# A change to a kernel

A Trainium2 kernel in Tile for eight cores. Each change is traced through the code before it is run; then its result is given, and at the end why.

## The inputs

From the reference program:

~~~python
kernel_name = 'mk_sandwich_d1_jaxref_r4_2db92d'
_drawn_inputs = setup_float32
def setup_float32(seed: int=0):
    np.random.seed(seed)
    _w = jnp.asarray
    def _L0_attn_setup():
        import jax, jax.numpy as jnp
        import numpy as np
        DIM = 256
        EPS = 1e-05
        def _layernorm(x, w, b):
            mu = jnp.mean(x, axis=-1, keepdims=True)
            var = jnp.mean(jnp.square(x - mu), axis=-1, keepdims=True)
            return (x - mu) * jax.lax.rsqrt(var + EPS) * w + b
        key = jax.random.key(0)
        ks = jax.random.split(key, 7)
        C = DIM
        x = jax.random.normal(ks[0], (4, 1024, C), dtype=jnp.float32)
        norm_w = jnp.ones((C,), dtype=jnp.float32)
        norm_b = jnp.zeros((C,), dtype=jnp.float32)
        s = 1.0 / np.sqrt(C)
        qkv_w = jax.random.uniform(ks[1], (3 * C, C), dtype=jnp.float32, minval=-s, maxval=s)
        qkv_b = jax.random.uniform(ks[2], (3 * C,), dtype=jnp.float32, minval=-s, maxval=s)
        proj_w = jax.random.uniform(ks[3], (C, C), dtype=jnp.float32, minval=-s, maxval=s)
        proj_b = jax.random.uniform(ks[4], (C,), dtype=jnp.float32, minval=-s, maxval=s)
        return {'x': x, 'norm_w': norm_w, 'norm_b': norm_b, 'qkv_w': qkv_w, 'qkv_b': qkv_b, 'proj_w': proj_w, 'proj_b': proj_b}
    _L0_attn_in = _L0_attn_setup()
    def _L0_ffn_setup():
        import jax, jax.numpy as jnp
        import numpy as np
        B, M, D = (4, 512, 256)
        N, P = (64, 32)
        key = jax.random.key(0)
        k1, k2, k3, k4 = jax.random.split(key, 4)
        x = jax.random.normal(k1, (B, M, D), dtype=jnp.float32)
        phi = jax.random.normal(k2, (D, N, P), dtype=jnp.float32) * (1.0 / np.sqrt(D))
        W = jax.random.normal(k3, (N, D, D), dtype=jnp.float32) * (1.0 / np.sqrt(D))
        b = jax.random.normal(k4, (N, D), dtype=jnp.float32) * 0.01
        return {'x': x, 'phi': phi, 'W': W, 'b': b}
    _L0_ffn_in = _L0_ffn_setup()
    _d = {'L0_attn_x': _L0_attn_in['x'], 'L0_attn_norm_w': _L0_attn_in['norm_w'], 'L0_attn_norm_b': _L0_attn_in['norm_b'], 'L0_attn_qkv_w': _L0_attn_in['qkv_w'], 'L0_attn_qkv_b': _L0_attn_in['qkv_b'], 'L0_attn_proj_w': _L0_attn_in['proj_w'], 'L0_attn_proj_b': _L0_attn_in['proj_b'], 'L0_ffn_phi': _L0_ffn_in['phi'], 'L0_ffn_W': _L0_ffn_in['W'], 'L0_ffn_b': _L0_ffn_in['b']}
    _x0 = _d['L0_attn_x']
    _d['L0_attn_x'] = jax.random.normal(jax.random.fold_in(jax.random.key(0), 1), (2, 2048, 256), dtype=_x0.dtype)
    del _x0
    return _d
def setup_float32(seed=0):
    import zlib
    import numpy as np
    out = dict(_drawn_inputs(seed))
    spreads = {'L0_attn_norm_w': (1.0, 0.2), 'L0_attn_norm_b': (0.0, 0.1)}
    factors = {'L0_attn_proj_b': 8.0, 'L0_ffn_b': 8.0}
    for name, (base, spread) in spreads.items():
        noise = np.random.default_rng([zlib.crc32(name.encode()), seed]).standard_normal(out[name].shape)
        drawn = base * np.exp(spread * noise) if base else spread * noise
        out[name] = jnp.asarray(drawn.astype(out[name].dtype))
    for name, factor in factors.items():
        out[name] = (out[name] * factor).astype(out[name].dtype)
    return out
def setup_inputs():
    return {k: jnp.asarray(v).astype(jnp.bfloat16) for k, v in setup_float32(0).items()}
~~~

## The kernel

This version passes the check below.

~~~python
from contextlib import ExitStack
from concourse import bass, mybir
from concourse.replica_groups import get_cc_xor_peer_info
GROUPS = [list(range(8))]
EPS = 1e-5
LIMIT = (24.0 / 16.0) ** 2
def input_shard_spec():
    cores = ("core_a", "core_b", "hbm")
    return {
        "L0_attn_x": (None, cores, None),
        "L0_ffn_W": (cores, None, None),
        "L0_ffn_b": (cores, None),
    }
def kernel(tc, ins, outs):
    nc = tc.nc
    bf = mybir.dt.bfloat16
    f32 = mybir.dt.float32
    A = mybir.ActivationFunctionType
    O = mybir.AluOpType
    E = mybir.EngineType
    x_d = ins["L0_attn_x"]
    out = outs[0]
    V, S_, G, P = nc.vector, nc.scalar, nc.gpsimd, nc.tensor
    with ExitStack() as es:
        cp = es.enter_context(tc.sbuf_pool(name="cp", bufs=1))
        wp = es.enter_context(tc.sbuf_pool(name="wp", bufs=2))
        psum = es.enter_context(tc.tile_pool(name="psum", bufs=1, space=bass.MemoryType.PSUM))
        turns = {"a": 0, "b": 0, "y": 0}
        def ps(tag, shape, name, dt=None):
            n = {"a": 2, "b": 3, "y": 1}[tag]
            i = turns[tag] % n
            turns[tag] += 1
            return psum.tile(shape, dt or f32, name=name, tag=f"{tag}{i}")
        def T(name, shape, dt=bf):
            return cp.tile(shape, dt, name=name)
        es.enter_context(tc.manual_schedule(engines={E.PE, E.DVE, E.Activation, E.SP, E.Pool}))
        x = T("x", [128, 4, 256])
        nc.sync.dma_start(out=x[:, 0:2, :], in_=x_d[0].rearrange("(j p) f -> p j f", p=128))
        nc.scalar.dma_start(out=x[:, 2:4, :], in_=x_d[1].rearrange("(j p) f -> p j f", p=128))
        qkv = T("qkv", [128, 6, 256])
        qkv_d = ins["L0_attn_qkv_w"].rearrange("(t p) c -> p t c", p=128)
        w_bc = T("w_bc", [128, 256])
        b_bc = T("b_bc", [128, 256])
        nc.sync.dma_start(out=b_bc[:], in_=ins["L0_attn_norm_b"][:].unsqueeze(0).to_broadcast([128, 256]))
        nc.sync.dma_start(out=qkv[:, 4:6, :], in_=qkv_d[:, 4:6, :])
        nc.sync.dma_start(out=w_bc[:], in_=ins["L0_attn_norm_w"][:].unsqueeze(0).to_broadcast([128, 256]))
        nc.sync.dma_start(out=qkv[:, 0:4, :], in_=qkv_d[:, 0:4, :])
        pw = T("pw", [128, 2, 256])
        nc.sync.dma_start(out=pw[:], in_=ins["L0_attn_proj_w"].rearrange("(t p) c -> p t c", p=128))
        qbias = T("qbias", [128, 6])
        nc.sync.dma_start(out=qbias[:], in_=ins["L0_attn_qkv_b"].rearrange("(t p) -> p t", p=128))
        pbz = T("pbz", [128, 256])
        G.memset(pbz[:], 0.0)
        nc.sync.dma_start(out=pbz[127:128, :], in_=ins["L0_attn_proj_b"][:].unsqueeze(0))
        phi = [T(f"phi{k}", [128, 2048]) for k in range(2)]
        phi_d = ins["L0_ffn_phi"].rearrange("(k p) n q -> p k (n q)", p=128)
        W = [T(f"W{k}", [128, 4, 2, 256]) for k in range(2)]
        W_d = ins["L0_ffn_W"].rearrange("n (k p) e -> p n k e", p=128)
        yb = T("yb", [128, 2, 256])
        zero = T("zero", [128, 512])
        V.memset(zero[:], 0.0)
        epst = T("epst", [128, 1], f32)
        V.memset(epst[:], EPS)
        warm = T("warm", [128, 1], f32)
        S_.activation(warm[:], epst[:], A.Sqrt)
        ident = T("ident", [128, 128])
        nident = T("nident", [128, 128])
        for tile_, val in ((ident, 1.0), (nident, -1.0)):
            G.memset(tile_[:], 0.0)
            G.affine_select(out=tile_[:], in_=tile_[:], pattern=[[-1, 128]], base=0,
                            channel_multiplier=1, compare_op=O.not_equal, fill=val)
        fin = [T(f"fin{t}", [128, 8, 256]) for t in range(4)]
        V.memset(fin[0][:, 1:8, :], 0.0)
        V.memset(fin[1][:, 1:8, :], 0.0)
        ones = T("ones", [128, 1])
        V.memset(ones[:], 1.0)
        gs = [T(f"gs{b}", [128, 8, 64]) for b in range(2)]
        gr = [T(f"gr{b}", [128, 8, 64]) for b in range(2)]
        tsb = T("tsb", [64, 256])
        tall = T("tall", [128, 4, 256])
        sls = [T(f"sls{g}", [128, 8, 256]) for g in range(4)]
        slr = [T(f"slr{g}", [128, 8, 256]) for g in range(4)]
        ysb = [T(f"ysb{q}", [128, 2, 256]) for q in range(2)]
        ey = [T(f"ey{q}", [128, 8, 2, 258]) for q in range(2)]
        for q in range(2):
            G.memset(ey[q][:, :, :, 256:258], 1.0)
        so = [g[:] for g in gr] + [tall[:]] + [s[:] for s in slr] + [e[:] for e in ey] + [f[:] for f in fin]
        cc = es.enter_context(tc.collective(replica_groups=GROUPS, shared_outs=so, sems=13))
        sems = cc.sems
        def dummy(n):
            wps = ps("y", [128, 512], "wps")
            for i in range(n):
                P.matmul(wps[:], lhsT=zero[:, 0:128], rhs=zero[:], start=i == 0, stop=i == n - 1)
        st = T("st", [128, 4, 6], f32)
        mv = T("mv", [128, 4, 2], f32)
        vv = T("vv", [128, 4], f32)
        rsq = T("rsq", [128, 4], f32)
        xm = [T(f"xm{t}", [128, 256]) for t in range(4)]
        ru = [T(f"ru{t}", [128, 256]) for t in range(4)]
        dummy(9)
        for t in range(4):
            V.bn_stats(out=st[:, t, :], in_=x[:, t, :])
        for t in range(4):
            V.bn_aggr(out=mv[:, t, :], in_=st[:, t, :])
        V.tensor_scalar(out=vv[:], in0=mv[:, :, 1], scalar1=1.0 + EPS, scalar2=EPS * EPS, op0=O.mult, op1=O.add)
        V.reciprocal(out=rsq[:], in_=vv[:])
        for t in range(4):
            S_.activation(xm[t][:, 255:256], vv[:, t:t + 1], A.Sqrt)
        def center(t):
            V.tensor_scalar(out=xm[t][:, 0:255], in0=x[:, t, 0:255], scalar1=mv[:, t, 0:1], scalar2=None, op0=O.subtract)
        center(0)
        center(1)
        S_.activation(ru[0][:], xm[0][:], A.Identity, scale=rsq[:, 0:1])
        V.tensor_scalar(out=ru[1][:], in0=xm[1][:], scalar1=rsq[:, 1:2], scalar2=None, op0=O.mult)
        center(2)
        center(3)
        S_.activation(ru[2][:], xm[2][:], A.Identity, scale=rsq[:, 2:3])
        V.tensor_scalar(out=ru[3][:], in0=xm[3][:], scalar1=rsq[:, 3:4], scalar2=None, op0=O.mult)
        gp = []
        for h in range(2):
            tt = (2 * h, 2 * h + 1)
            g_ = ps("a", [128, 2, 256], "gp")
            gp.append(g_)
            for kc in range(2):
                for j in range(2):
                    P.matmul(g_[:, kc, :], lhsT=xm[tt[j]][:, kc * 128:kc * 128 + 128], rhs=ru[tt[j]][:],
                             start=j == 0, stop=j == 1)
        def gs_evac(b):
            S_.copy(out=gs[b][:].rearrange("p s (k j) -> p k s j", k=4),
                    in_=gp[b][:].rearrange("p k (c s j) -> p (k c) s j", c=2, s=8))
            inc = cc.remote_dma_broadcast_einops(gr[b][:], gs[b][:], remote_sem=sems[b], rearrange="R p S f -> S p R f")
            cc.wait_inc(sems[b], inc, acquire=[gr[b][:]])
        junk = T("junk", [128, 6, 256])
        cb = T("cb", [128, 6], f32)
        s255 = T("s255", [128, 6], f32)
        qw = T("qw", [128, 6, 256])
        wt = T("wt", [128, 6, 256])
        for o in (4, 5, 0, 1, 2, 3):
            G.tensor_tensor(out=junk[:, o, :], in0=qkv[:, o, :], in1=b_bc[:], op=O.mult)
        def cbsum(o):
            S_.activation(junk[:, o, :], junk[:, o, :], A.Identity, accum_out=cb[:, o:o + 1])
        def fold_w(a, b):
            V.tensor_tensor(out=qw[:, a:b, :], in0=qkv[:, a:b, :], in1=w_bc[:].unsqueeze(1).to_broadcast([128, b - a, 256]), op=O.mult)
        def fold_s(a, b):
            V.tensor_copy(out=s255[:, a:b], in_=qw[:, a:b, 255])
        def fold_x(a, b):
            for o in range(a, b):
                V.tensor_scalar(out=wt[:, o, 0:255], in0=qw[:, o, 0:255], scalar1=s255[:, o:o + 1], scalar2=None, op0=O.subtract)
        def col255(a, b):
            V.tensor_tensor(out=wt[:, a:b, 255], in0=cb[:, a:b], in1=qbias[:, a:b], op=O.add)
        ve = T("ve", [128, 4], f32)
        rho = T("rho", [128, 4], f32)
        rq = T("rq", [128, 4], f32)
        evv = T("evv", [128, 4], f32)
        diag = [T(f"diag{t}", [128, 128]) for t in range(4)]
        xc = [T(f"xc{t}", [128, 256]) for t in range(4)]
        pwT = T("pwT", [128, 2, 256])
        xmT = T("xmT", [128, 2, 512])
        Am = T("Am", [128, 2, 256])
        Qm = T("Qm", [128, 2, 256])
        ptp = ps("b", [128, 2, 256], "ptp", bf)
        utp = ps("b", [128, 2, 512], "utp", bf)
        gsum = T("gsum", [128, 2, 2, 32])
        g4 = [T(f"g4{b}", [128, 4, 64]) for b in range(2)]
        def gtree(b, k):
            if k == 0:
                V.tensor_tensor(out=g4[b][:], in0=gr[b][:, 0:4, :], in1=gr[b][:, 4:8, :], op=O.add)
            elif k == 1:
                V.tensor_tensor(out=g4[b][:, 0:2, :], in0=g4[b][:, 0:2, :], in1=g4[b][:, 2:4, :], op=O.add)
            else:
                V.tensor_tensor(out=gsum[:, :, b, :], in0=g4[b][:, 0, :].rearrange("p (k j) -> p k j", k=2),
                                in1=g4[b][:, 1, :].rearrange("p (k j) -> p k j", k=2), op=O.add)
        for oc in range(2):
            for ec in range(2):
                P.transpose(ptp[:, oc, ec * 128:ec * 128 + 128], pw[:, ec, oc * 128:oc * 128 + 128], ident[:])
        for kc in range(2):
            for t in range(4):
                P.transpose(utp[:, kc, t * 128:t * 128 + 128], xm[t][:, kc * 128:kc * 128 + 128], ident[:])
        fold_w(4, 6)
        V.tensor_scalar(out=ve[:], in0=mv[:, :, 1], scalar1=EPS, scalar2=None, op0=O.add)
        fold_s(4, 6)
        V.reciprocal(out=rq[:], in_=ve[:])
        gs_evac(0)
        gs_evac(1)
        fold_x(4, 6)
        cbsum(4)
        cbsum(5)
        V.tensor_copy(out=pwT[:], in_=ptp[:])
        V.tensor_tensor(out=rq[:], in0=rq[:], in1=vv[:], op=O.mult)
        S_.activation(rho[:], rq[:], A.Sqrt)
        for t in range(4):
            G.tensor_tensor(out=diag[t][:], in0=ident[:], in1=rho[:, t:t + 1].to_broadcast([128, 128]), op=O.mult)
        fold_w(0, 4)
        col255(4, 6)
        qp = ps("b", [128, 2, 256], "qp")
        for ic in range(2):
            for oc in range(2):
                P.matmul(qp[:, ic, :], lhsT=wt[:, 4 + oc, ic * 128:ic * 128 + 128], rhs=pwT[:, oc, :],
                         start=oc == 0, stop=oc == 1)
        S_.copy(out=xmT[:, 1, :], in_=utp[:, 1, :])
        cbsum(0)
        S_.copy(out=Qm[:], in_=qp[:])
        for o in range(1, 4):
            cbsum(o)
        S_.copy(out=xmT[:, 0, :], in_=utp[:, 0, :])
        nc.sync.dma_start(out=phi[0][:], in_=phi_d[:, 0, :])
        V.tensor_copy(out=phi[1][0:1, 0:1], in_=gs[1][0:1, 0, 0:1])
        nc.sync.dma_start(out=phi[1][:], in_=phi_d[:, 1, :])
        fold_s(0, 4)
        gtree(0, 0)
        fold_x(0, 1)
        gtree(0, 1)
        fold_x(1, 2)
        gtree(0, 2)
        gtree(1, 0)
        fold_x(2, 3)
        gtree(1, 1)
        fold_x(3, 4)
        gtree(1, 2)
        dummy(3)
        ops = {}
        for j in range(2):
            op_ = ps("a", [128, 2, 512], "op")
            for b in range(2):
                t = 2 * b + j
                ops[t] = op_[:, b, 0:256]
                P.matmul(ops[t], lhsT=diag[t][:], rhs=x[:, t, :], start=True, stop=False)
                P.matmul(ops[t], lhsT=xmT[:, 1, t * 128:t * 128 + 128], rhs=pbz[:], start=False, stop=False)
        tp = ps("b", [64, 256], "tp")
        for kc in range(2):
            P.matmul(tp[:], lhsT=gsum[:, kc].rearrange("p b j -> p (b j)"), rhs=Qm[:, kc, :], start=kc == 0, stop=kc == 1)
        col255(0, 4)
        V.tensor_copy(out=tsb[:], in_=tp[:])
        inc = 0
        for i in range(4):
            inc += cc.remote_dma_broadcast_einops(tall[:, i, :], tsb[16 * i:16 * i + 16, :], remote_sem=sems[2],
                                                  repeat="R p e -> S (R p) e")
        cc.wait_inc(sems[2], inc, acquire=[tall[:]])
        ap_ = ps("b", [128, 2, 256], "ap")
        for ic in range(2):
            for oc in range(2):
                P.matmul(ap_[:, ic, :], lhsT=wt[:, oc, ic * 128:ic * 128 + 128], rhs=wt[:, 2 + oc, :],
                         start=oc == 0, stop=oc == 1)
        S_.mul(out=Am[:], in_=ap_[:], mul=1.0 / 16.0)
        V.tensor_scalar(out=evv[:], in0=vv[:], scalar1=EPS, scalar2=None, op0=O.mult)
        for t in range(4):
            V.tensor_scalar(out=xc[t][:], in0=x[:, t, :], scalar1=mv[:, t, 0:1], scalar2=None, op0=O.subtract)
        sqp = [T(f"sqp{k}", [128, 2048]) for k in range(2)]
        for h in range(4):
            c = slice(512 * h, 512 * h + 512)
            G.tensor_tensor(out=sqp[1][:, c], in0=phi[1][:, c], in1=phi[1][:, c], op=O.mult)
        for t in range(2, 4):
            G.memset(fin[t][:, 1:8, :], 0.0)
        dummy(2)
        rps = [ps("b", [128, 512], f"rp{j}") for j in range(2)]
        Rm = [T(f"Rm{j}", [128, 512]) for j in range(2)]
        for jc in range(2):
            for ic in (1, 0):
                P.matmul(rps[jc][:], lhsT=Am[:, ic, jc * 128:jc * 128 + 128], rhs=xmT[:, ic, :], start=ic == 1, stop=ic == 0)
        S_.activation(sqp[0][:, 0:1024], phi[0][:, 0:1024], A.Square)
        S_.copy(out=Rm[0][:], in_=rps[0][:])
        V.tensor_copy(out=Rm[1][:], in_=rps[1][:])
        for k in range(2):
            V.tensor_copy(out=W[k][0:1, 0, 0, 0:1], in_=tsb[0:1, 0:1])
            nc.sync.dma_start(out=W[k][:], in_=W_d[:, 4 * k:4 * k + 4])
        for i in range(4):
            nc.sync.dma_start(out=yb[32 * i:32 * i + 32, :, :],
                              in_=ins["L0_ffn_b"][i::4, :].unsqueeze(0).to_broadcast([32, 2, 256]))
        def pair(ap, j):
            return ap.rearrange("p (b j) -> p j b", j=2)[:, j]
        x1 = [T(f"x1{t}", [128, 256]) for t in range(4)]
        z = [T(f"z{t}", [128, 256]) for t in range(4)]
        ac = [T(f"ac{t}", [128, 256]) for t in range(4)]
        junk3 = T("junk3", [128, 256])
        st2 = [T(f"st2{t}", [128, 6], f32) for t in range(4)]
        mv2 = [T(f"mv2{j}", [128, 2, 2], f32) for j in range(2)]
        small = {n: [T(f"{n}{j}", [128, 2], f32) for j in range(2)]
                 for n in ("v2", "rc2", "r2", "nma", "q", "qq", "lo", "cov", "v3", "sd3", "r3", "r23")}
        v2, rc2, r2, nma, q_, qq, lo, cov, v3, sdx, r3, r23 = small.values()
        dg3 = [T(f"dg3{t}", [128, 128]) for t in range(4)]
        dg23 = [T(f"dg23{t}", [128, 128]) for t in range(4)]
        zT = T("zT", [128, 2, 512])
        zd = [T(f"zd{j}", [128, 2, 128]) for j in range(2)]
        for t in (0, 2, 1, 3):
            for kc in range(2):
                P.matmul(ops[t], lhsT=Rm[kc][:, t * 128:t * 128 + 128], rhs=tall[:, 2 * (t // 2) + kc, :], start=False, stop=kc == 1)
        def stats2(j, b):
            V.bn_stats(out=st2[2 * b + j][:], in_=ops[2 * b + j])
        def cross(j, b):
            t = 2 * b + j
            V.scalar_tensor_tensor(out=junk3[:], in0=ops[t], scalar=2.0 / 256.0, in1=xc[t][:], op0=O.mult, op1=O.mult,
                                   accum_out=cov[j][:, b:b + 1])
        def aggr2(j, b):
            V.bn_aggr(out=mv2[j][:, b, :], in_=st2[2 * b + j][:])
        def var2(j):
            V.tensor_tensor(out=v2[j][:], in0=mv2[j][:, :, 1], in1=pair(evv[:], j), op=O.add)
            V.tensor_scalar(out=nma[j][:], in0=mv2[j][:, :, 0], scalar1=-1.0, scalar2=None, op0=O.mult)
            V.reciprocal(out=rc2[j][:], in_=v2[j][:])
            S_.activation(r2[j][:], rc2[j][:], A.Sqrt)
        def q2(j):
            V.tensor_tensor(out=q_[j][:], in0=mv2[j][:, :, 1], in1=rc2[j][:], op=O.mult)
        def q3(j):
            V.tensor_tensor(out=qq[j][:], in0=q_[j][:], in1=pair(ve[:], j), op=O.add)
        def q4(j):
            V.tensor_scalar(out=lo[j][:], in0=qq[j][:], scalar1=-1.0, scalar2=EPS, op0=O.mult, op1=O.add)
        def centered(j, b):
            S_.activation(ac[2 * b + j][:], ops[2 * b + j], A.Identity, bias=nma[j][:, b:b + 1])
        def var3(j):
            for b in range(2):
                c = slice(b, b + 1)
                V.scalar_tensor_tensor(out=v3[j][:, c], in0=cov[j][:, c], scalar=r2[j][:, c], in1=lo[j][:, c], op0=O.mult, op1=O.max)
            for b in range(2):
                c = slice(b, b + 1)
                S_.activation(sdx[j][:, c], v3[j][:, c], A.Sqrt, bias=qq[j][:, c])
        def rstd3(j):
            V.reciprocal(out=r3[j][:], in_=sdx[j][:])
            for b in range(2):
                S_.activation(dg3[2 * b + j][:], (ident, nident)[b][:], A.Identity, scale=r3[j][:, b:b + 1])
            V.tensor_tensor(out=r23[j][:], in0=r2[j][:], in1=r3[j][:], op=O.mult)
            for b in range(2):
                V.tensor_scalar(out=dg23[2 * b + j][:], in0=(ident, nident)[b][:], scalar1=r23[j][:, b:b + 1], scalar2=None, op0=O.mult)
        def zdiff(j):
            zdp = ps("b", [128, 2, 128], "zdp")
            for kc in range(2):
                c = slice(kc * 128, kc * 128 + 128)
                for i, (a_, d_) in enumerate(((xc, dg3), (ac, dg23))):
                    for b in range(2):
                        P.matmul(zdp[:, kc, :], lhsT=a_[2 * b + j][:, c], rhs=d_[2 * b + j][:], start=i + b == 0, stop=i + b == 2)
            S_.copy(out=zd[j][:], in_=zdp[:])
        def x1_mm(t):
            b, j = divmod(t, 2)
            V.scalar_tensor_tensor(out=x1[t][:], in0=ac[t][:], scalar=r2[j][:, b:b + 1], in1=x[:, t, :], op0=O.mult, op1=O.add)
        def z_mm(t):
            b, j = divmod(t, 2)
            V.tensor_scalar(out=z[t][:], in0=x1[t][:], scalar1=mv[:, t, 0:1], scalar2=r3[j][:, b:b + 1], op0=O.subtract, op1=O.mult)
        stats2(0, 0)
        stats2(0, 1)
        aggr2(0, 0)
        cross(0, 0)
        aggr2(0, 1)
        var2(0)
        centered(0, 0)
        centered(0, 1)
        cross(0, 1)
        q2(0)
        stats2(1, 0)
        q3(0)
        q4(0)
        var3(0)
        stats2(1, 1)
        rstd3(0)
        dummy(8)
        zdiff(0)
        aggr2(1, 0)
        aggr2(1, 1)
        cross(1, 0)
        var2(1)
        centered(1, 0)
        centered(1, 1)
        cross(1, 1)
        q2(1)
        x1_mm(0)
        q3(1)
        q4(1)
        var3(1)
        x1_mm(2)
        rstd3(1)
        S_.activation(warm[:], epst[:], A.Exp)
        S_.activation(sqp[0][:, 1024:2048], phi[0][:, 1024:2048], A.Square)
        phv = [p_[:].rearrange("p (s g f) -> p g s f", s=8, g=4) for p_ in phi]
        S = T("S", [128, 4], f32)
        def colsum():
            sp = ps("b", [128, 4], "sp")
            for b in range(2):
                for dc in range(2):
                    for j in range(2):
                        P.matmul(sp[:, 2 * b + dc:2 * b + dc + 1], lhsT=z[2 * b + j][:, dc * 128:dc * 128 + 128], rhs=ones[:],
                                 start=j == 0, stop=j == 1)
            V.tensor_scalar(out=S[:], in0=sp[:], scalar1=0.5, scalar2=None, op0=O.mult)
        th = [[T(f"th{j}{h}", [128, 2, 512]) for h in range(2)] for j in range(2)]
        def dmm(h, j):
            dp = ps("a", [128, 2, 512], "dp")
            for i in range(2):
                for kc in range(2):
                    P.matmul(dp[:, i, :], lhsT=zd[j][:, kc, :], rhs=phv[kc][:, 2 * h + i], start=kc == 0, stop=kc == 1)
            S_.activation(th[j][h][:], dp[:], A.Tanh, scale=0.5)
        def smm(g, b, dc):
            i = 2 * b + dc
            slp = ps("b", [128, 512], "slp")
            for j in range(2):
                P.matmul(slp[:], lhsT=z[2 * b + j][:, dc * 128:dc * 128 + 128], rhs=th[j][g // 2][:, g % 2, :], start=j == 0, stop=j == 1)
            dst = sls[g][:, :, i * 64:i * 64 + 64]
            src = slp[:].rearrange("p (s f) -> p s f", s=8)
            sg = 0.5 if b == 0 else -0.5
            if dc == 0:
                V.tensor_scalar(out=dst, in0=src, scalar1=sg, scalar2=S[:, i:i + 1], op0=O.mult, op1=O.add)
            else:
                S_.activation(dst, src, A.Identity, scale=sg, bias=S[:, i:i + 1])
        def ssend(g):
            inc = cc.remote_dma_broadcast_einops(slr[g][:], sls[g][:], remote_sem=sems[3 + g], rearrange="R p S f -> S p R f")
            cc.wait_inc(sems[3 + g], inc, acquire=[slr[g][:]])
        s4 = [T(f"s4{g}", [128, 4, 256]) for g in range(4)]
        ss = [T(f"ss{g}", [128, 256]) for g in range(4)]
        def slsum(g, k):
            if k == 0:
                V.tensor_tensor(out=s4[g][:], in0=slr[g][:, 0:4, :], in1=slr[g][:, 4:8, :], op=O.add)
            elif k == 1:
                V.tensor_tensor(out=s4[g][:, 0:2, :], in0=s4[g][:, 0:2, :], in1=s4[g][:, 2:4, :], op=O.add)
            else:
                V.tensor_tensor(out=ss[g][:], in0=s4[g][:, 0, :], in1=s4[g][:, 1, :], op=O.add)
        def ymm(q):
            yp = ps("y", [128, 2, 256], "yp")
            for b in range(2):
                for dc in range(2):
                    for i in range(4):
                        g = 2 * q + i // 2
                        h = i % 2
                        c0 = (2 * b + dc) * 64 + h * 32
                        n = 2 * g + h
                        P.matmul(yp[32 * i:32 * i + 32, b, :], lhsT=ss[g][:, c0:c0 + 32], rhs=W[n // 4][:, n % 4, dc, :],
                                 start=dc == 0, stop=dc == 1, tile_position=(0, 32 * i))
            V.tensor_tensor(out=ysb[q][:], in0=yp[:], in1=yb[:, q, :].unsqueeze(1).to_broadcast([128, 2, 256]), op=O.add)
            inc = cc.remote_dma_broadcast_einops(ey[q][:, :, :, 0:256], ysb[q][:], remote_sem=sems[7 + q], repeat="R p b e -> S p R b e")
            cc.wait_inc(sems[7 + q], inc, acquire=[ey[q][:]])
        PT = [T(f"PT{k}", [128, 2, 512]) for k in range(8)]
        def lT(k):
            lp = ps("a", [128, 2, 512], "lp")
            for h in range(2):
                blk = 2 * k + h
                for kc in range(2):
                    P.matmul(lp[:, h, :], lhsT=phi[kc][:, blk * 128:blk * 128 + 128], rhs=zT[:, kc, :], start=kc == 0, stop=kc == 1)
            S_.activation(PT[k][:], lp[:], A.Exp)
        dmm(0, 0)
        dmm(1, 0)
        zdiff(1)
        for t in (1, 3):
            x1_mm(t)
        for t in range(4):
            z_mm(t)
        dmm(0, 1)
        dmm(1, 1)
        colsum()
        ztp = ps("b", [128, 2, 512], "ztp", bf)
        for t in range(4):
            for kc in range(2):
                P.transpose(ztp[:, kc, t * 128:t * 128 + 128], z[t][:, kc * 128:kc * 128 + 128], ident[:])
        V.tensor_copy(out=zT[:], in_=ztp[:])
        nrm = ps("b", [128, 16], "nrm")
        for blk in range(16):
            for k in range(2):
                P.matmul(nrm[:, blk:blk + 1], lhsT=sqp[k][:, blk * 128:blk * 128 + 128], rhs=ones[:], start=k == 0, stop=k == 1)
        nmax = T("nmax", [128, 1])
        V.tensor_reduce(out=nmax[:], in_=nrm[:], op=O.max, axis=mybir.AxisListType.X)
        order = ((0, 0), (0, 1), (1, 0), (1, 1))
        for g in range(2):
            for bd in order:
                smm(g, *bd)
            ssend(g)
            if g == 0:
                nrow = ps("y", [1, 128], "nrow")
                P.matmul(nrow[:], lhsT=nmax[:], rhs=ident[:], start=True, stop=True)
                ntop = T("ntop", [1, 1], f32)
                flag = T("flag", [1, 1], mybir.dt.int32)
                V.tensor_reduce(out=ntop[:], in_=nrow[:], op=O.max, axis=mybir.AxisListType.X)
                V.tensor_scalar(out=flag[:], in0=ntop[:], scalar1=LIMIT, scalar2=None, op0=O.is_gt)
        for t in range(2, 4):
            V.tensor_copy(out=fin[t][0:1, 0, 0:1], in_=fin[t][0:1, 1, 0:1])
        smm(2, 0, 0)
        smm(2, 0, 1)
        smm(2, 1, 0)
        slsum(0, 0)
        smm(2, 1, 1)
        ssend(2)
        smm(3, 0, 0)
        slsum(0, 1)
        smm(3, 0, 1)
        smm(3, 1, 0)
        slsum(0, 2)
        smm(3, 1, 1)
        ssend(3)
        for k in range(3):
            slsum(1, k)
        lT(0)
        lT(1)
        ymm(0)
        lT(2)
        lT(3)
        for k in range(3):
            slsum(2, k)
        for k in range(3):
            slsum(3, k)
        lT(4)
        lT(5)
        ymm(1)
        lT(6)
        lT(7)
        unsafe = nc.values_load(flag[0:1, 0:1], engines=[E.PE, E.DVE, E.Activation], min_val=0, max_val=1)
        with tc.If(unsafe > 0):
            for t in range(4):
                lt = [ps("a", [128, 2, 512], "lt") for _ in range(2)]
                mx = wp.tile([128, 2], f32, name="mx")
                nmx = wp.tile([128, 1], f32, name="nmx")
                et = wp.tile([128, 2048], bf, name="et")
                for h in range(2):
                    for i in range(2):
                        c = (2 * h + i) * 512
                        for kc in range(2):
                            P.matmul(lt[h][:, i, :], lhsT=zT[:, kc, t * 128:t * 128 + 128], rhs=phi[kc][:, c:c + 512], start=kc == 0, stop=kc == 1)
                    V.tensor_reduce(out=mx[:, h:h + 1], in_=lt[h][:].rearrange("p i f -> p (i f)"), op=O.max, axis=mybir.AxisListType.X)
                V.tensor_tensor(out=nmx[:], in0=mx[:, 0:1], in1=mx[:, 1:2], op=O.max)
                V.tensor_scalar(out=nmx[:], in0=nmx[:], scalar1=-1.0, scalar2=None, op0=O.mult)
                for h in range(2):
                    S_.activation(et[:, h * 1024:h * 1024 + 1024], lt[h][:].rearrange("p i f -> p (i f)"), A.Exp, bias=nmx[:])
                for h in range(2):
                    tr = ps("b", [128, 4, 2, 128], "tr", bf)
                    for k in range(4):
                        for q in range(2):
                            c = (8 * h + 2 * k + q) * 128
                            P.transpose(tr[:, k, q, :], et[:, c:c + 128], ident[:])
                    for k in range(4):
                        V.tensor_copy(out=PT[4 * h + k][:, :, t * 128:t * 128 + 128], in_=tr[:, k])
        S_.activation(warm[:], epst[:], A.Sqrt)
        fps = {}
        def omm(t, q):
            if q == 0:
                fps[t] = ps("b" if t < 3 else "y", [128, 257], "fp")
            for k in range(8):
                P.matmul(fps[t][:], lhsT=PT[k][:, q, t * 128:t * 128 + 128], rhs=ey[q][:, k, t // 2, 0:257],
                         start=q == 0 and k == 0, stop=q == 1 and k == 7)
        st3 = [T(f"st3{t}", [128, 6], f32) for t in range(4)]
        mv3 = [T(f"mv3{t}", [128, 2], f32) for t in range(4)]
        ss3 = [T(f"ss3{t}", [128, 1], f32) for t in range(4)]
        sd3 = [T(f"sd3{t}", [128, 1], f32) for t in range(4)]
        r4 = [T(f"r4{t}", [128, 1], f32) for t in range(4)]
        fc = [T(f"fc{t}", [128, 256]) for t in range(4)]
        def norm(t):
            fp = fps[t]
            S_.activation(ss3[t][:], fp[:, 256:257], A.Square, scale=EPS ** 0.5)
            V.bn_stats(out=st3[t][:], in_=fp[:, 0:256])
            V.bn_aggr(out=mv3[t][:], in_=st3[t][:])
            S_.activation(sd3[t][:], mv3[t][:, 1:2], A.Sqrt, bias=ss3[t][:])
            V.tensor_scalar(out=fc[t][:], in0=fp[:, 0:256], scalar1=mv3[t][:, 0:1], scalar2=None, op0=O.subtract)
            V.reciprocal(out=r4[t][:], in_=sd3[t][:])
        def deliver(t):
            b, j = divmod(t, 2)
            V.scalar_tensor_tensor(out=fin[t][:, 0, :], in0=fc[t][:], scalar=r4[t][:], in1=x1[t][:], op0=O.mult, op1=O.add)
            masks = {}
            for arm in tc.SwitchCoreId([E.Pool], n=128):
                r = arm.logical % 8
                if r:
                    to = get_cc_xor_peer_info(arm.logical, r, node_id_4=arm.node_id_4)
                    cc.remote_dma(fin[t][:, r, :], fin[t][:, 0, :], remote_sem=sems[9 + t], pid=to.peer_pid,
                                  routing_id=to.peer_routing_id, dma_engine_mask=to.peer_dma_mask)
                else:
                    total = 0
                    for k in range(1, 8):
                        frm = get_cc_xor_peer_info(arm.logical + k, k, node_id_4=arm.node_id_4)
                        total += frm.peer_dma_mask.bit_count()
                    cc.wait_inc(sems[9 + t], total, acquire=[fin[t][:, 1:8, :]])
            nc.sync.dma_start(out=out[b].rearrange("(r j p) e -> j p r e", r=8, j=2)[j], in_=fin[t][:])
        for t, q in ((0, 0), (1, 0), (0, 1), (1, 1), (2, 0), (2, 1), (3, 0), (3, 1)):
            omm(t, q)
        for t in range(4):
            norm(t)
            deliver(t)
~~~

## The check

Each version is built for the chip and then run in the instruction-level simulator with its race detector on. The run must end, and the outputs must be finite and agree with the reference within bounds. A version can fail by a data race, a semaphore race, a deadlock, NaN or inf, wrong values, a read of memory that it has not written, or a refusal by the build. The simulator fills memory that was never written with NaN and refuses most reads of bytes that still belong to an earlier tile. Tile gives a tile its slot at its first write; tiles of one tag take their slots in the order in which the code first writes them, while other ready work may be reordered; a deadlock over slots is found when the kernel is built.

## Change 1, to the kernel above

~~~diff
--- before.py
+++ after.py
@@ -197,12 +197,13 @@
             for oc in range(2):
                 P.matmul(qp[:, ic, :], lhsT=wt[:, 4 + oc, ic * 128:ic * 128 + 128], rhs=pwT[:, oc, :],
                          start=oc == 0, stop=oc == 1)
-        S_.copy(out=xmT[:, 1, :], in_=utp[:, 1, :])
         cbsum(0)
+        cbsum(1)
         S_.copy(out=Qm[:], in_=qp[:])
-        for o in range(1, 4):
-            cbsum(o)
-        S_.copy(out=xmT[:, 0, :], in_=utp[:, 0, :])
+        cbsum(2)
+        cbsum(3)
+        for kc in (1, 0):
+            S_.copy(out=xmT[:, kc, :], in_=utp[:, kc, :])
         nc.sync.dma_start(out=phi[0][:], in_=phi_d[:, 0, :])
         V.tensor_copy(out=phi[1][0:1, 0:1], in_=gs[1][0:1, 0, 0:1])
         nc.sync.dma_start(out=phi[1][:], in_=phi_d[:, 1, :])
@@ -217,16 +218,8 @@
         gtree(1, 1)
         fold_x(3, 4)
         gtree(1, 2)
-        dummy(3)
-        ops = {}
-        for j in range(2):
-            op_ = ps("a", [128, 2, 512], "op")
-            for b in range(2):
-                t = 2 * b + j
-                ops[t] = op_[:, b, 0:256]
-                P.matmul(ops[t], lhsT=diag[t][:], rhs=x[:, t, :], start=True, stop=False)
-                P.matmul(ops[t], lhsT=xmT[:, 1, t * 128:t * 128 + 128], rhs=pbz[:], start=False, stop=False)
-        tp = ps("b", [64, 256], "tp")
+        dummy(5)
+        tp = ps("y", [64, 256], "tp")
         for kc in range(2):
             P.matmul(tp[:], lhsT=gsum[:, kc].rearrange("p b j -> p (b j)"), rhs=Qm[:, kc, :], start=kc == 0, stop=kc == 1)
         col255(0, 4)
@@ -242,6 +235,14 @@
                 P.matmul(ap_[:, ic, :], lhsT=wt[:, oc, ic * 128:ic * 128 + 128], rhs=wt[:, 2 + oc, :],
                          start=oc == 0, stop=oc == 1)
         S_.mul(out=Am[:], in_=ap_[:], mul=1.0 / 16.0)
+        ops = {}
+        for j in range(2):
+            op_ = ps("a", [128, 2, 512], "op")
+            for b in range(2):
+                t = 2 * b + j
+                ops[t] = op_[:, b, 0:256]
+                P.matmul(ops[t], lhsT=diag[t][:], rhs=x[:, t, :], start=True, stop=False)
+                P.matmul(ops[t], lhsT=xmT[:, 1, t * 128:t * 128 + 128], rhs=pbz[:], start=False, stop=False)
         V.tensor_scalar(out=evv[:], in0=vv[:], scalar1=EPS, scalar2=None, op0=O.mult)
         for t in range(4):
             V.tensor_scalar(out=xc[t][:], in0=x[:, t, :], scalar1=mv[:, t, 0:1], scalar2=None, op0=O.subtract)
@@ -251,15 +252,14 @@
             G.tensor_tensor(out=sqp[1][:, c], in0=phi[1][:, c], in1=phi[1][:, c], op=O.mult)
         for t in range(2, 4):
             G.memset(fin[t][:, 1:8, :], 0.0)
-        dummy(2)
         rps = [ps("b", [128, 512], f"rp{j}") for j in range(2)]
         Rm = [T(f"Rm{j}", [128, 512]) for j in range(2)]
         for jc in range(2):
             for ic in (1, 0):
                 P.matmul(rps[jc][:], lhsT=Am[:, ic, jc * 128:jc * 128 + 128], rhs=xmT[:, ic, :], start=ic == 1, stop=ic == 0)
         S_.activation(sqp[0][:, 0:1024], phi[0][:, 0:1024], A.Square)
-        S_.copy(out=Rm[0][:], in_=rps[0][:])
-        V.tensor_copy(out=Rm[1][:], in_=rps[1][:])
+        V.tensor_copy(out=Rm[0][:], in_=rps[0][:])
+        S_.copy(out=Rm[1][:], in_=rps[1][:])
         for k in range(2):
             V.tensor_copy(out=W[k][0:1, 0, 0, 0:1], in_=tsb[0:1, 0:1])
             nc.sync.dma_start(out=W[k][:], in_=W_d[:, 4 * k:4 * k + 4])
@@ -268,6 +268,7 @@
                               in_=ins["L0_ffn_b"][i::4, :].unsqueeze(0).to_broadcast([32, 2, 256]))
         def pair(ap, j):
             return ap.rearrange("p (b j) -> p j b", j=2)[:, j]
+        x1c = [T(f"x1c{t}", [128, 256]) for t in range(4)]
         x1 = [T(f"x1{t}", [128, 256]) for t in range(4)]
         z = [T(f"z{t}", [128, 256]) for t in range(4)]
         ac = [T(f"ac{t}", [128, 256]) for t in range(4)]
@@ -275,10 +276,9 @@
         st2 = [T(f"st2{t}", [128, 6], f32) for t in range(4)]
         mv2 = [T(f"mv2{j}", [128, 2, 2], f32) for j in range(2)]
         small = {n: [T(f"{n}{j}", [128, 2], f32) for j in range(2)]
-                 for n in ("v2", "rc2", "r2", "nma", "q", "qq", "lo", "cov", "v3", "sd3", "r3", "r23")}
-        v2, rc2, r2, nma, q_, qq, lo, cov, v3, sdx, r3, r23 = small.values()
+                 for n in ("v2", "rc2", "r2", "nma", "q", "qq", "lo", "cov", "v3", "sd3", "r3")}
+        v2, rc2, r2, nma, q_, qq, lo, cov, v3, sdx, r3 = small.values()
         dg3 = [T(f"dg3{t}", [128, 128]) for t in range(4)]
-        dg23 = [T(f"dg23{t}", [128, 128]) for t in range(4)]
         zT = T("zT", [128, 2, 512])
         zd = [T(f"zd{j}", [128, 2, 128]) for j in range(2)]
         for t in (0, 2, 1, 3):
@@ -312,61 +312,58 @@
             for b in range(2):
                 c = slice(b, b + 1)
                 S_.activation(sdx[j][:, c], v3[j][:, c], A.Sqrt, bias=qq[j][:, c])
+        def x1_mm(t):
+            b, j = divmod(t, 2)
+            V.scalar_tensor_tensor(out=x1c[t][:], in0=ac[t][:], scalar=r2[j][:, b:b + 1], in1=xc[t][:], op0=O.mult, op1=O.add)
         def rstd3(j):
             V.reciprocal(out=r3[j][:], in_=sdx[j][:])
-            for b in range(2):
-                S_.activation(dg3[2 * b + j][:], (ident, nident)[b][:], A.Identity, scale=r3[j][:, b:b + 1])
-            V.tensor_tensor(out=r23[j][:], in0=r2[j][:], in1=r3[j][:], op=O.mult)
-            for b in range(2):
-                V.tensor_scalar(out=dg23[2 * b + j][:], in0=(ident, nident)[b][:], scalar1=r23[j][:, b:b + 1], scalar2=None, op0=O.mult)
+            S_.activation(dg3[j][:], ident[:], A.Identity, scale=r3[j][:, 0:1])
+            V.tensor_scalar(out=dg3[2 + j][:], in0=nident[:], scalar1=r3[j][:, 1:2], scalar2=None, op0=O.mult)
         def zdiff(j):
             zdp = ps("b", [128, 2, 128], "zdp")
             for kc in range(2):
-                c = slice(kc * 128, kc * 128 + 128)
-                for i, (a_, d_) in enumerate(((xc, dg3), (ac, dg23))):
-                    for b in range(2):
-                        P.matmul(zdp[:, kc, :], lhsT=a_[2 * b + j][:, c], rhs=d_[2 * b + j][:], start=i + b == 0, stop=i + b == 2)
+                for b in (1, 0):
+                    P.matmul(zdp[:, kc, :], lhsT=x1c[2 * b + j][:, kc * 128:kc * 128 + 128], rhs=dg3[2 * b + j][:], start=b == 1, stop=b == 0)
             S_.copy(out=zd[j][:], in_=zdp[:])
-        def x1_mm(t):
-            b, j = divmod(t, 2)
-            V.scalar_tensor_tensor(out=x1[t][:], in0=ac[t][:], scalar=r2[j][:, b:b + 1], in1=x[:, t, :], op0=O.mult, op1=O.add)
         def z_mm(t):
             b, j = divmod(t, 2)
-            V.tensor_scalar(out=z[t][:], in0=x1[t][:], scalar1=mv[:, t, 0:1], scalar2=r3[j][:, b:b + 1], op0=O.subtract, op1=O.mult)
+            V.tensor_scalar(out=z[t][:], in0=x1c[t][:], scalar1=r3[j][:, b:b + 1], scalar2=None, op0=O.mult)
         stats2(0, 0)
         stats2(0, 1)
         aggr2(0, 0)
         cross(0, 0)
         aggr2(0, 1)
+        cross(0, 1)
         var2(0)
         centered(0, 0)
         centered(0, 1)
-        cross(0, 1)
         q2(0)
-        stats2(1, 0)
         q3(0)
         q4(0)
         var3(0)
+        x1_mm(0)
+        x1_mm(2)
+        rstd3(0)
+        dummy(13)
+        zdiff(0)
+        dummy(2)
+        stats2(1, 0)
         stats2(1, 1)
-        rstd3(0)
-        dummy(8)
-        zdiff(0)
         aggr2(1, 0)
+        cross(1, 0)
         aggr2(1, 1)
-        cross(1, 0)
+        cross(1, 1)
         var2(1)
         centered(1, 0)
         centered(1, 1)
-        cross(1, 1)
         q2(1)
-        x1_mm(0)
         q3(1)
         q4(1)
         var3(1)
-        x1_mm(2)
+        x1_mm(1)
+        x1_mm(3)
         rstd3(1)
         S_.activation(warm[:], epst[:], A.Exp)
-        S_.activation(sqp[0][:, 1024:2048], phi[0][:, 1024:2048], A.Square)
         phv = [p_[:].rearrange("p (s g f) -> p g s f", s=8, g=4) for p_ in phi]
         S = T("S", [128, 4], f32)
         def colsum():
@@ -433,9 +430,7 @@
         dmm(0, 0)
         dmm(1, 0)
         zdiff(1)
-        for t in (1, 3):
-            x1_mm(t)
-        for t in range(4):
+        for t in (0, 2, 1, 3):
             z_mm(t)
         dmm(0, 1)
         dmm(1, 1)
@@ -520,6 +515,8 @@
                     for k in range(4):
                         V.tensor_copy(out=PT[4 * h + k][:, :, t * 128:t * 128 + 128], in_=tr[:, k])
         S_.activation(warm[:], epst[:], A.Sqrt)
+        for t in range(4):
+            V.tensor_scalar(out=x1[t][:], in0=x1c[t][:], scalar1=mv[:, t, 0:1], scalar2=None, op0=O.add)
         fps = {}
         def omm(t, q):
             if q == 0:
~~~

### Trace

1. Hunks in order.
- ACT order: `cbsum(0..3)` around the `Qm` copy; both `xmT` copies follow, kc 1 then 0. Touches junk, cb, utp, qp.
- `dummy(3)` becomes `dummy(5)`; the `ops` block leaves this place; `tp` moves from tag b to tag y.
- The `ops` block returns after `S_.mul(out=Am...)`.
- `dummy(2)` is removed before `rps`; the `Rm` evacuations swap engines.
- New `x1c` tiles, four of [128,256] bf16; `r23` and `dg23` are removed.
- `x1_mm` now writes `x1c` from `xc`; `rstd3`, `zdiff` and `z_mm` are rewritten; the call order around them changes, with `dummy(13)` and `dummy(2)`.
- `S_.activation(sqp[0][:, 1024:2048], phi[0][:, 1024:2048], A.Square)` is removed.
- The late `x1_mm` calls for 1 and 3 go; the `z_mm` order is 0, 2, 1, 3.
- `x1` is written from `x1c` after the If.

2. ACT order. Does each `cb` column exist before its reader? `col255(0, 4)` on DVE reads `cb[:, 0:4]`; the four `cbsum` calls are written before it, on another engine, and Tile tracks the dependency. `Qm` needs only `qp`. Neither xmT half waits on anything issued later: `utp` comes from transposes long before. The first xmT readers on PE are now the `ops` matmuls, written after both copies. This closes.

3. PSUM slots, tag b. By hand with three slots: ptp b0, utp b1, qp b2, then (tp gone) ap b0, rp0 b1, rp1 b2, zdp(0) b0, zdp(1) b1, sp b2, ztp b0, nrm b1, slp from b2 on. Is any slot freed only by work queued behind its new owner?
- ap on b0 needs `V.tensor_copy(out=pwT...)`, early on DVE.
- rp0 on b1 needs both `xmT` copies, which precede `S_.mul(out=Am...)` on ACT; fine.
- rp1 on b2 needs the Qm copy; zdp(0) on b0 needs the Am read; zdp(1) on b1 needs the Rm[0] copy; sp on b2 needs the Rm[1] copy; ztp on b0 needs zd[0]; nrm on b1 needs zd[1].

Each releasing read is written earlier and depends on nothing later. No cycle on b.

4. Tags a and y. gp takes a0 and a1, and `gs_evac(0)` and `gs_evac(1)` free them. op takes a0 and a1 next, now after ap. dmm(0,0) takes a0 after the readers of ops[0] and ops[2]: `stats2(0,*)`, `cross(0,*)`, `centered(0,*)`. dmm(1,0) takes a1 after the j=1 readers; all precede it in the text, and none uses `th` or zd[1]. On y the sequence is dummy(9), dummy(5), tp, dummy(13), dummy(2), ymm's yp and nrow. dummy(13) waits for the tsb copy from tp, which hangs on gsum and Qm only. Banks: a 2×2, b 3, y 1, eight in all. `tp` at [64,256] f32 is 1 KiB of a bank. Closed.

5. Accumulation. In `ops`, each (j,b) has its own 2 KiB bank, since op_ is [128,2,512] f32. The diag matmul starts it; the pbz matmul and the two `Rm` matmuls add, with stop at kc=1. Moving the block keeps these ahead of the `for t in (0, 2, 1, 3)` loop. In the new `zdiff`, kc=0 runs b=1 with start and b=0 with stop; then kc=1 clears the bank's bits. By the Trainium skill's PSUM page only bits are cleared, not data, and the kc=0 sum is finished by then. No partial sum is lost.

6. Algebra. `x1c = ac*r2 + xc`, where xc = x − mu. The old x1 was ac*r2 + x, so the later `x1 = x1c + mv[:, t, 0:1]` restores it. z was (x1 − mu)·r3, now x1c·r3: equal. zd uses dg3[j] = ident·r3[:,0] and dg3[2+j] = nident·r3[:,1], so x1c₀·r3₀ − x1c₁·r3₁, the old sum regrouped. All four dg3 tiles are written, two per `rstd3`. x1c 0 and 2 are written before `zdiff(0)`, 1 and 3 before `zdiff(1)`. x1 is written before `deliver` reads it. bf16 rounding moves slightly only.

7. Statistics order. `cross(0, 1)` is now before `var2(0)`; it reads ops[2] and xc[2], both present. `var3(0)` reads cov, r2, lo and qq, all written before. ACT and DVE on one op bank: Tile serialises same-bank pairs. SBUF grows by 2048 bytes for x1c, less 1024 for dg23 and a little for r23. New operands are SBUF tensors with [128,1] f32 scalars, ordinary for DVE and ACT.

8. The removed Square. Who now writes `sqp[0][:, 1024:2048]`? The tile is `sqp = [T(f"sqp{k}", [128, 2048]) ...]`. Writers: the GpSimd loop, h=0..3, fills `sqp[1][:, c]` only, all 2048 columns. `S_.activation(sqp[0][:, 0:1024], phi[0][:, 0:1024], A.Square)` fills the first half of sqp[0]. No other hunk adds a writer, and no printed line widens the first-half call.

Readers: `P.matmul(nrm[:, blk:blk + 1], lhsT=sqp[k][:, blk * 128:blk * 128 + 128], rhs=ones[:], ...)`, blk 0..15, k 0 and 1.
- blk=0, k=0: columns 0:128, written.
- blk=7: 896:1024, written.
- blk=8: 1024:1152, never written.
- blk=15: 1920:2048, never written.

Eight matmuls read bytes with no writer. The pool has bufs=1 and `sqp[0]` its own name, so nothing else provides data; the fill is NaN.

9. nrm columns 8..15 would be NaN unless the read itself is refused. The `flag` comparison might hide NaN from the outputs, so an output comparison is not what would necessarily catch it. The first event is the matmul's read of unwritten memory, on every schedule.

10. Remaining places: the remote sends, semaphores 0 to 12 and their `wait_inc` calls are untouched, and `tall` is still fed from tsb after the tp copy. The Exp and Sqrt warm calls write `warm` only.

11. Weighing. Slot order, accumulation and algebra hold. The certain fault is the lost second half of sqp[0], read by nrm at blk=8, k=0. The expected report is an uninitialised read; a NaN on the way is the same fault under another name and ranks second. The forecast is failure by a read of memory never written.

Verdict before the run: it reads memory that it has not written, or goes out of bounds (chance of passing: 4 in 100).

### Result

The version read memory that it had not written, or went out of bounds.

~~~text
concourse.bass_interp.WorkerFailure: Worker process crashed during simulation: 1 (exit code 1), 2 (exit code 1), 3 (exit code 1), 4 (exit code 1), 5 (exit code 1), 6 (exit code 1), 7 (exit code 1), 8 (exit code 1)
Worker 1 raised RuntimeError: Attempt to read data for sbuf tensor sqp0_358 (id: 82) accessed memory that's uninitialized
(The other workers' errors are in this exception's `raised`, and on stderr.)
~~~

## Trying a fix

Step 8 found this fault: the refused tensor `sqp0_358` is `sqp[0]`, whose columns 1024:2048 lost their only writer, and all eight workers stop there. Widening the remaining Square supplies both halves before `nrm`, while the removed second call stays removed.

~~~diff
--- before.py
+++ after.py
@@ -258,5 +258,5 @@
             for ic in (1, 0):
                 P.matmul(rps[jc][:], lhsT=Am[:, ic, jc * 128:jc * 128 + 128], rhs=xmT[:, ic, :], start=ic == 1, stop=ic == 0)
-        S_.activation(sqp[0][:, 0:1024], phi[0][:, 0:1024], A.Square)
+        S_.activation(sqp[0][:], phi[0][:], A.Square)
         V.tensor_copy(out=Rm[0][:], in_=rps[0][:])
         S_.copy(out=Rm[1][:], in_=rps[1][:])
~~~

The one call now writes all 2048 columns, and `phi[0]` is loaded whole by an earlier DMA, so every `nrm` operand has a writer. No tile or PSUM slot is added, and the call waits on nothing that follows it. The remaining risk is a fault hidden behind the early stop, in the moved `ops` block, the new slot order or the extra bf16 rounding through `x1c`. Steps 3 to 6 hold, so a pass is likely. Chance of passing: 93 in 100.

The patched version passed the check.

The patched version passed in the simulator and was not run on a chip. The patch cures the fault; it gives up the split that let the `Rm[1]` copy follow a half-width Square. The deleted line could also return after the Exp warm call. "All eight workers stop there" goes too far: eight crashed, but only Worker 1's error is printed. "Steps 3 to 6 hold" is false for step 4, where `nrow` precedes both `yp` tiles.

## Why change 1 failed

By the check's own text, a version can fail by a read of memory that it has not written, and here such a read was refused. Before the change, the half-width Square after the Exp warm call protected the upper `nrm` blocks.

On a chip (not run), for the upper 1024 of the 2048 columns of `phi`, the share of the squared norm that comes from `phi[0]` would be summed from leftover bytes, so `flag` could choose either path. The guard against large exponents would be unsound, though outputs need not go wrong for these inputs.

The trace in hindsight. The forecast was right, and by the real cause. Step 8 decided it. Step 4 is false in one place: "ymm's yp and nrow" gives the wrong order on y. `nrow` is first written in the g == 0 trip, before `ymm(0)`; then come two `yp` tiles and `fp` for t = 3, which the step leaves out. The slip does not touch the verdict. The result settles step 9's doubt: the read itself was refused. The pass of the patched version, which keeps every other edit of the change, agrees in the simulator with what steps 2 to 7 conclude, though it tests no hunk alone. No step rested on left-out lines.

To carry over. When a change deletes a line that writes any part of a tile, list the remaining writers by range and run each reader's loop over its whole range.
